# A change to a kernel

A Trainium2 kernel in raw Bass. Each change is traced through the code before it is run; then its result is given, and at the end why.

## The inputs

From the reference program:

~~~python
kernel_name = 'mk_conv_seq_d2_conv_nchw512_367a32'
~~~

The reference program's inputs, by name, type and shape:

~~~text
x: float32 [8, 512, 32, 32]
L0_conv_gn1_scale: float32 [512]
L0_conv_gn1_bias: float32 [512]
L0_conv_w_qkv: float32 [1536, 512]
L0_conv_b_qkv: float32 [1536]
L0_conv_w_proj: float32 [512, 512]
L0_conv_b_proj: float32 [512]
L0_conv_gn2_scale: float32 [512]
L0_conv_gn2_bias: float32 [512]
L1_conv_v_qkv: float32 [1536, 512]
L1_conv_g_qkv: float32 [1536]
L1_conv_v_out: float32 [512, 512]
L1_conv_g_out: float32 [512]
~~~

## The kernel

This version passes the check below. Parts that the changes do not touch are left out, as marked.

~~~python
import concourse.bass as bass
from concourse import mybir
from contextlib import ExitStack
B, C, N = 8, 512, 1024
HEADS = 8
CH = C // HEADS
P = 128
KB = C // P
NT = N // P
HALF = 512
PAIRS = HEADS // 2
UNITS0 = HEADS * 2
UNITS = UNITS0 + 2
STEPS0 = 4 * UNITS0
GN_EPS = 1e-5
RMS_EPS = 1e-4
RES = 2.0 ** -0.5
f32 = mybir.dt.float32
f32r = mybir.dt.float32r
ACT = mybir.ActivationFunctionType
ALU = mybir.AluOpType
AX = mybir.AxisListType
QK_STEPS = (5, 7, 8, 10)
def qk_part(step):
    if step % 16 in QK_STEPS and step < STEPS0 - 16:
        return 4 * (step // 16 + 1) + QK_STEPS.index(step % 16)
    return None
MOVED = [4 * pair for pair in range(PAIRS - 1)]
MOVED_SLOTS = [8 * u + s for u in MOVED for s in range(4, NT)]
def of_moved(step, table):
    unit = 4 * (step // 16)
    return [8 * unit + s for s in table.get(step % 16, ())] if unit in MOVED else []
def transposed(step):
    n = 2 * (step - LAG)
    return [m for m in (n, n + 1) if m >= 0 and m not in MOVED_SLOTS]
def valued(step):
    n = 2 * (step - LAG) - 2
    return [m for m in (n, n + 1) if m >= 0 and m not in MOVED_SLOTS]
SQUARES = {7: (4, 5), 8: (6, 7)}
MOVED_HI = {7: (4, 5), 8: (6, 7)}
MOVED_LO = {7: (4, 5), 9: (6, 7)}
MOVED_VALUES = {9: (4, 5), 10: (6, 7)}
def a_parts(step):
    return [divmod(i, 2) for i, at in enumerate(A_STEPS) if at == step]
def last_values(step):
    return {0: 4, 1: 5, 2: 6, 6: 7}.get(step)
A_STEPS = (47, 49, 51, 53, 57, 60)
BIG = [("qk", j) for j in range(4)] + [("v", i) for i in range(2)]
for _step in range(STEPS0):
    if qk_part(_step) is not None:
        BIG.append(("qk", qk_part(_step)))
    BIG.append(("s", _step))
BIG += [("proj", k) for k in range(KB)] + [("g", 1), ("g", 2)]
BIG += [("y", 0), ("y", 1), ("y", 2), ("y", 3), ("u", 0), ("u", 1), ("u", 2)]
BIG += [("u", s) for s in range(3, NT)] + [("s1", t) for t in range(NT)]
NBIG = len(BIG)
assert NBIG % 2 == 0
HI = [key for key in BIG if key[0] in ("v", "qk", "y", "u")]
SETUP_BIG = 3 * KB
BIG_BASE = SETUP_BIG
DVE_LINKS = 18
# ... lines 62 to 64 left out
GN_PER_BATCH = GN2_PARTS + 1
X_SCALE_STEPS = (50, 52, 54, 56)
LAG = 5
CREDIT = 1
QUARTERS = 4
EXCHANGE = QUARTERS * QUARTERS * 16
def build(nc, x, wv_t, wp_t, wqk_t, v_qkv, v_out, wo_t, vecs, consts, out):
    ctx = ExitStack()
    with ctx:
        def sb(name, shape, dt=f32):
            return ctx.enter_context(nc.sbuf_tensor(name, shape, dt))
        def ps(name, cols):
            return ctx.enter_context(nc.psum_tensor(name, [P, cols], f32))
        def sem(name):
            return ctx.enter_context(nc.semaphore(name))
        d_wv = nc.dram_tensor("d_wv", [P, 4096], f32)
        d_wp = nc.dram_tensor("d_wp", [P, 4096], f32)
        d_qk = nc.dram_tensor("d_qk", [PAIRS, P, 2048], f32)
        d_g = nc.dram_tensor("d_g", [P, 4096], f32)
        d_m = nc.dram_tensor("d_m", [P, 4096], f32)
        d_u = nc.dram_tensor("d_u", [P, 4096], f32)
        d_r = nc.dram_tensor("d_r", [N], f32)
        d_e = nc.dram_tensor("d_e", [P // QUARTERS, QUARTERS, KB, HALF], f32)
        X = sb("X", [P, KB, N])
        XA = sb("XA", [P, KB, N])
        HH = sb("HH", [P, KB, N], f32r)
        HL = sb("HL", [P, KB, N], f32r)
        VT = sb("VT", [P, NT, N], f32r)
        ST = sb("ST", [P, 10, N], f32r)
        PB = sb("PB", [P, 8, N])
        PT = sb("PT", [P, 4, 2, HALF], f32r)
        W = [sb("W0", [P, 4096], f32r), sb("W1", [P, 4096], f32r)]
        RB = sb("RB", [P, N])
# ... lines 98 to 117 left out
        PT1 = W[1][:, 2048:4096].rearrange("p (s h n) -> p s h n", s=2, h=2)
        def pt_slot(u, s):
            if u < UNITS0:
                return PT[:, s % 4, :, :]
            if s < 4:
                return PT[:, s, :, :]
            return ST[:, s, :].rearrange("p (h n) -> p h n", h=2) if s < 6 else PT1[:, s - 6, :, :]
        def v_heads(start, stop):
            return VT[:, start:stop, :].rearrange("p t n -> p (t n)").rearrange("p (q x d) -> p q x d", x=4, d=CH)
        def stack(kind, head):
            return ST[:, {"q": 0, "kh": 2, "kl": 4}[kind] + head, :]
        def unstacked(kind, part):
            return ST[:, 6 + 2 * kind + part, :]
        F = W[0][:, :].bitcast(f32).rearrange("p (q t n) -> p q t n", q=QUARTERS, t=KB)
        F0 = X[:, 0:2, :].rearrange("p a (b n) -> p (a b) n", n=HALF).rearrange("p q (t n) -> p q t n", t=KB)
        def squared(s):
            return X[:, 2 + (s - 4) // 2, HALF * (s % 2):HALF * (s % 2) + HALF]
        def made_count(b, n):
            return b * (8 * UNITS0 - len(MOVED_SLOTS)) + n + 1 - len([m for m in MOVED_SLOTS if m <= n])
        def squared_count(b, n):
            return b * len(MOVED_SLOTS) + MOVED_SLOTS.index(n) + 1
        def keys_by_turn(pair, half, row):
            if half and 4 * pair in MOVED:
                return row.rearrange("p (q r s) -> p s q r", q=QUARTERS, s=4)
            return row.rearrange("p (s q r) -> p s q r", q=QUARTERS, s=4)
        def turned(c, s):
            return PB[:, 4 * c + s // 2, HALF * (s % 2):HALF * (s % 2) + HALF]
        def out_bank(use):
            return (ops[0], ops[1], tps[0], tps[1])[use % 4]
        def by_quarter(row):
            return row.rearrange("p (q s r) -> p s q r", q=QUARTERS, s=NT)
        def gram_half(k, half):
            if k in (0, KB - 1):
                return (ops if k == 0 else tps)[half][:]
            return None
        def scaled(i):
            return PB[:, NT - 1, :] if i < NT - 1 else RB[:]
        def x1(part, k):
            return ST[:, 6 + 2 * part + k, :] if k < 2 else (HH, HL)[part][:, k, :]
        def y1(part, k):
            return (HH, HL)[part][:, k, :] if k < 2 else ST[:, 2 * part + k - 2, :]
        w_full = [w[:, :].rearrange("p (h k n) -> p h k n", h=2, k=KB) for w in W]
        def w_qk(pair):
            w = W[1 if pair < 2 else 0][:, 2048 * (pair % 2):2048 * (pair % 2) + 2048]
            return w.rearrange("p (h k n) -> p h k n", h=2, k=KB)
# ... lines 163 to 188 left out
        s_prod_lo = sem("prod_lo")
        s_stored_g = sem("stored_g")
        s_dve_step = sem("dve_step")
        s_expo_set = sem("s_expo_set")
        s_const_set = sem("const_set")
        s_x_next = sem("x_next")
        s_x_res = sem("x_res")
        s_ld_wv = sem("ld_wv")
        s_ld_wp = sem("ld_wp")
        s_ld_g = sem("ld_g")
        s_ld_m = sem("ld_m")
        s_ld_u = sem("ld_u")
        s_moved_out = sem("moved_out")
        s_moved = sem("moved")
        s_squared = sem("squared")
        s_values_read = sem("values_read")
        s_stack_a = sem("stack_a")
        s_stack_b = sem("stack_b")
        s_out_done = sem("out_done")
        s_big_full = sem("big_full")
        s_big_hi = sem("big_hi")
        s_v_full = sem("v_full")
        s_v_hi = sem("v_hi")
        s_v_ready = sem("v_ready")
        s_nat_ready = sem("nat_ready")
        s_t_full = sem("t_full")
        s_pt_hi = sem("pt_hi")
        s_pt_ready = sem("pt_ready")
        s_o_full = sem("o_full")
        s_row_max = sem("row_max")
        s_exp_done = sem("exp_done")
# ... lines 220 to 265 left out
        def each_batch(eng, body):
            with eng.Fori(0, B - 1) as b:
                body(b, False)
            body(B - 1, True)
        def w1_block(j, start=0, stop=HALF):
            return PB[:, j // 2, HALF * (j % 2) + start:HALF * (j % 2) + stop]
        def qk_part_of(tile, part):
            return tile.rearrange("p (k n) -> p k n", k=KB)[:, :, P * part:P * part + P]
        def wqk_stage(i):
            return XA[:, (2, 3, 0, 1)[i], :]
        def w1_parts(j):
            slot = (4, 5, 6, 7, 8, 9, 0, 1, 0, 1, 2, 3)[j]
            row = HH[:, slot, :] if slot < 4 else HL[:, slot - 4, :] if slot < 8 else ST[:, slot, :]
            return row[:, 0:HALF], row[:, HALF:N]
        def product_stage(i):
            return (ST[:, 4:8, :].rearrange("p a n -> p (a n)"), ST[:, 0:4, :].rearrange("p a n -> p (a n)"),
                    PT[:, :, :, :].rearrange("p a h n -> p (a h n)"))[i]
        def product_tile(i):
            k = i % KB
            if i // KB == 0:
                return big[k // 2][:, HALF * (k % 2):HALF * (k % 2) + HALF]
            if i // KB == 1:
                return (ops[0], ops[1], tps[0], tps[1])[k][:]
            return big[0][:, HALF * (k % 2):HALF * (k % 2) + HALF]
        def product_parts(i):
            k = i % KB
            if i // KB == 1:
                return [(slice(0, HALF), SCALE1)]
            if i // KB == 2:
                return [(slice(0, HALF), 1.0)]
            return [(slice(P * k, P * k + P), 1.0)] + ([(slice(P * k + P, HALF), 2.0)] if k < KB - 1 else [])
        def big_at(b, key):
            return BIG.index(key)
        def big_count(b, key):
            return BIG_BASE + b * NBIG + big_at(b, key) + 1
        def hi_count(b, key):
            return b * len(HI) + HI.index(key) + 1
        def own_wait(eng):
            eng.sem_inc(s_waited, 1)
        def src_x(b):
            return x[b].rearrange("(k p) n -> p k n", p=P)
        @block.sync
        def _(sp):
# ... lines 309 to 326 left out
            def store_qk(i, done):
                sp.dma_start(d_qk[i], VT[:, 2 * i:2 * i + 2, :].rearrange("p a n -> p (a n)").bitcast(f32)).then_inc(done, 16)
# ... lines 329 to 359 left out
            def move_quarters(b, u):
                if u:
                    sp.wait_ge(s_squared, squared_count(b, 8 * (u - 4) + NT - 1))
                    own_wait(sp)
                for t in range(KB):
                    sp.wait_ge(s_p_norm, b * 72 + 4 * u + t + 1)
                    own_wait(sp)
                    sp.dma_start(d_e.ap().rearrange("p q t n -> q p t n")[:, :, t, :], PB[:, t, HALF:N]).then_inc(s_moved_out, 16)
                sp.wait_ge(s_moved_out, (b * len(MOVED) + MOVED.index(u) + 1) * 16 * KB)
                own_wait(sp)
                for q in range(QUARTERS):
# ... lines 371 to 373 left out
            def body(b, last):
# ... lines 375 to 397 left out
                stack_head(b, 3, 0)
                sp.wait_ge(s_pt_ready, b * 144 + MOVED_SLOTS[-1] + 1)
                own_wait(sp)
                sp.dma_start(X[:], src_x(b)).then_inc(s_x_res, 16)
# ... lines 402 to 456 left out
        def _(pe):
            mm = nc.tensor.matmul
            def split_product(dst, stat, mov, ks):
                n, i = 3 * len(ks), 0
                for k in ks:
                    for sp_, mp_ in ((0, 0), (0, 1), (1, 0)):
                        last = mm(dst, stat(sp_, k), mov(mp_, k), start=(i == 0), stop=(i == n - 1))
                        i += 1
                return last
            def group_means(n, out_cols, rows, bias, done):
                pe.wait_ge(s_gn_mean, n)
                last = mm(out_cols, gavg[:], mv[:, rows, 0], start=True, stop=bias is None)
                if bias is not None:
                    last = mm(out_cols, gavg[:], bias, start=False, stop=True)
                last.then_inc(done, 1)
            def group_vars(n, out_cols, rows, done):
                mm(out_cols, gavg[:], mv[:, rows, 1], start=True, stop=False)
                pe.wait_ge(s_gn_var, n)
                mm(out_cols, gavg[:], dev[:, rows], start=False, stop=True).then_inc(done, 1)
# ... lines 476 to 506 left out
            def body(b, last_batch):
                def released(key):
                    i = big_at(b, key)
                    if i >= 2:
                        kind, k = BIG[i - 2]
                        reader, per = {"v": (s_v_ready, 6), "qk": (s_nat_ready, 16), "s": (s_exp_done, 72),
                                       "proj": (s_pr_ready, 4),
                                       "g": (s_prod_ready, 4),
                                       "y": (s_y_ready, 4), "u": (s_vp_ready, 8), "s1": (s_s1_ready, 8)}[kind]
                        pe.wait_ge(reader, b * per + k + 1)
                    return big[i % 2]
                pe.wait_ge(s_hn_ready, b * KB + KB)
                def project_v(i):
                    t = released(("v", i))
                    for s in (2 * i, 2 * i + 1):
                        last = split_product(t[:, HALF * (s % 2):HALF * (s % 2) + HALF],
                                             lambda h, k: (HH, HL)[h][:, k, P * s:P * s + P],
                                             lambda h, k: w_full[0][:, h, k, :], range(KB))
                    last.then_inc(s_big_full, 1)
                def project_last_v(s, ks=range(KB)):
                    if s == 4:
                        pe.wait_ge(s_y_out, b * 8 + CREDIT)
                    if s >= 6 and ks[0] == 0:
                        pe.wait_ge(s_v_ready, b * 6 + s - 3)
                    for k in ks:
                        for i, (hp, wp) in enumerate(((0, 0), (0, 1), (1, 0))):
                            last = mm(ops[s % 2][:], (HH, HL)[hp][:, k, P * s:P * s + P], w_full[0][:, wp, k, :],
                                      start=(k == 0 and i == 0), stop=(k == KB - 1 and i == 2))
                    if ks[-1] == KB - 1:
                        last.then_inc(s_v_full, 1)
                def project_qk(j):
                    pair, what, half = j // 4, j % 4 // 2, j % 2
                    if j % 4 == 0:
                        pe.wait_ge(ld_qk[pair], b * 16 + 16)
                    t = released(("qk", j))
                    cols = slice(HALF * half, HALF * half + HALF)
                    split_product(t[:, 0:HALF], lambda h, k: w_qk(pair)[:, h, k, P * what:P * what + P],
                                  lambda h, k: (HH, HL)[h][:, k, cols], range(KB)).then_inc(s_big_full, 1)
# ... lines 545 to 588 left out
                def out_block(t, o, half, k):
                    cols = slice(HALF * half, HALF * half + HALF)
                    for i, (wp, ap) in enumerate(((0, 0), (0, 1), (1, 0))):
                        last = mm(t[:, cols], w_full[1][:, wp, k, P * o:P * o + P], (HH, HL)[ap][:, k, cols],
                                  start=(k == 0 and i == 0), stop=(k == PAIRS - 1 and i == 2))
                    if half == 0 and k == PAIRS - 1:
                        last.then_inc(s_proj_half, 1)
                    return last
                def last_pair_ready(half):
                    pe.wait_ge(s_a_hi, b * 8 + 7 + half)
                    pe.wait_ge(s_a_lo_last, b * 2 + 1 + half)
# ... lines 600 to 637 left out
                def gn2_means(c):
                    rows = slice(2 * c, 2 * c + 2)
                    group_means(GN_PER_BATCH * b + 2 + c, tps[0][:, 0:2], rows, bp[:, rows], s_gn2_full)
                def gn2_vars(c):
                    group_vars(GN_PER_BATCH * b + 2 + c, tps[1][:, 0:2], slice(2 * c, 2 * c + 2), s_gn2_full)
# ... lines 643 to 670 left out
                def from_x1(t, k, slot, blocks):
                    for half in range(2):
                        cols = slice(HALF * half, HALF * half + HALF)
                        to = t[:, cols] if t is not None else gram_half(k, half)
                        for j in blocks:
                            for i, (wp, xp) in enumerate(((0, 0), (0, 1), (1, 0))):
                                last = mm(to, w_full[slot][:, wp, j, P * k:P * k + P], x1(xp, j)[:, cols],
                                          start=(j == 0 and i == 0), stop=(j == (k if slot == 0 else KB - 1) and i == 2))
                    return last
                def x1_block(j):
                    pe.wait_ge(s_xc_lo, b * KB + j + 1)
                def project_vp(s):
                    t = released(("u", s))
                    split_product(t[:, 0:HALF], lambda h, k: x1(h, k)[:, P * s:P * s + P],
                                  lambda h, k: w_full[0][:, h, k, :], range(KB)).then_inc(s_big_full, 1)
# ... lines 686 to 705 left out
                def project_y(k):
                    from_x1(released(("y", k)), k, 1, range(KB)).then_inc(s_big_full, 1)
# ... lines 708 to 723 left out
                def scores1(i):
                    t = released(("s1", i))
                    for half in range(2):
                        cols = slice(HALF * half, HALF * half + HALF)
                        last = split_product(t[:, cols], lambda h, k: y1(h, k)[:, P * i:P * i + P],
                                             lambda h, k: x1(h, k)[:, cols], range(KB))
                    last.then_inc(s_big_full, 1)
                def values1(c, e, s):
                    use = 4 * c + e
                    if s == 0:
                        if use >= 4:
                            pe.wait_ge(s_y_out, b * 8 + use - 3 + CREDIT)
                        elif use >= 2 and not last_batch:
                            pe.wait_ge(s_gn_veps, GN_PER_BATCH * (b + 1) + 1)
                    if e < 2:
                        pe.wait_ge(s_pt_ready, b * 144 + 8 * (UNITS0 + c) + s + 1)
                    ptb = pt_slot(UNITS0 + c, s)
                    for i, (vp, pp) in enumerate(((0, 0), (0, 1), (1, 0))):
                        col = HALF * vp + P * e
                        last = mm(out_bank(use)[:], VT[:, s, col:col + P], ptb[:, pp, :],
                                  start=(s == 0 and i == 0), stop=(s == 7 and i == 2))
                    if s == 7:
                        last.then_inc(s_o_full, 1)
# ... lines 747 to 749 left out
                for i in range(NT):
                    scores1(i)
                    if i == 5 and not last_batch:
                        group_means(GN_PER_BATCH * (b + 1) + 1, tps[0][:, 0:KB], every, None, s_gn1_full)
                    if i == 6 and not last_batch:
                        group_vars(GN_PER_BATCH * (b + 1) + 1, tps[1][:, 0:KB], every, s_gn1_full)
                pe.wait_ge(s_vp_ready, b * 8 + 8)
# ... lines 757 to 765 left out
        def _(act):
            act_fn = nc.scalar.activation
            def square_sums(n, src, col):
                if n > 1:
                    act.wait_ge(s_square_sum, n - 1)
                act_fn(RB[:, 0:HALF], src, ACT.Square, accum_out=ssq[:, col:col + 1]).then_inc(s_square_sum, 1)
            def product_hi(i):
                act.wait_ge(s_big_full, i + 1)
                if i == 0:
                    act.wait_ge(s_const_set, 1)
                for cols, factor in product_parts(i):
                    at = HALF * (i % KB)
                    last = act_fn(product_stage(i // KB)[:, at + cols.start:at + cols.stop], product_tile(i)[:, cols],
                                  ACT.Copy, scale=factor)
                last.then_inc(s_prod_hi, 1)
            def w1_hi(j):
                if j in (6, 7):
                    act.wait_ge(s_block_read, j - 5)
                act_fn(w1_parts(j)[0], w1_block(j), ACT.Copy, scale=wscale[:, j:j + 1]).then_inc(s_w_hi, 1)
            def wqk_hi(i):
                act.wait_ge(s_in_qk[i // 2], 32)
                for part, factor in ((0, SCALE0), (1, 1.0)):
                    last = act_fn(qk_part_of(VT[:, 2 * i, :], part), qk_part_of(wqk_stage(i), part),
                                  ACT.Copy, scale=factor)
                last.then_inc(s_split_hi, 1)
            for i in range(2):
# ... lines 792 to 813 left out
            act.wait_ge(s_in_l0, 32)
            act_fn(W[0][:, 0:2048], X[:, 0:2, :].rearrange("p a n -> p (a n)"), ACT.Copy).then_inc(s_split_hi, 1)
            act_fn(W[1][:, 0:2048], X[:, 2:4, :].rearrange("p a n -> p (a n)"), ACT.Copy).then_inc(s_split_hi, 1)
            for i in range(2 * KB):
                product_hi(i)
# ... lines 819 to 821 left out
            def norm_hi(n):
                for k in range(KB):
                    act.wait_ge(s_hn_f, n * 4 + k + 1)
                    act_fn(HH[:, k, :], XA[:, k, :], ACT.Copy).then_inc(s_hn_hi, 1)
            product_hi(2 * KB)
            norm_hi(0)
# ... lines 828 to 830 left out
            def body(b, last_batch):
                def full(key):
                    act.wait_ge(s_big_full, big_count(b, key))
                    return big[big_at(b, key) % 2]
                def v_hi(i):
                    t = full(("v", i))
                    act_fn(v_heads(2 * i, 2 * i + 2)[:, :, 0:4:3, :], t[:, :].rearrange("p (q x d) -> p q x d", x=2, d=CH), ACT.Copy)\
                        .then_inc(s_big_hi, 1)
                def last_v_hi(s):
                    act.wait_ge(s_v_full, b * 4 + s - 3)
                    act_fn(v_heads(s, s + 1)[:, :, 0:4:3, :], ops[s % 2][:].rearrange("p (q x d) -> p q x d", x=2, d=CH),
                           ACT.Copy).then_inc(s_v_hi, 1)
                def qk_hi(j):
                    t = full(("qk", j))
                    pair, what, half = j // 4, j % 4 // 2, j % 2
                    if pair:
                        act.wait_ge(s_stack_a, (b * PAIRS + pair) * 96)
                        act.wait_ge(s_stack_b, (b * PAIRS + pair) * 96)
                    to, of = unstacked(what, 0)[:, HALF * half:HALF * half + HALF], t[:, 0:HALF]
                    if what:
                        to, of = keys_by_turn(pair, half, to), of.rearrange("p (s q r) -> p s q r", q=QUARTERS, s=4)
                    act_fn(to, of, ACT.Identity,
                           bias=(bq, bk)[what][:, pair:pair + 1])\
                        .then_inc(s_big_hi, 1)
                def exps(u, tb):
                    t = full(("s", 4 * u + tb))
                    act.wait_ge(s_row_max, b * 64 + 4 * u + tb + 1)
                    i = 4 * (u % 2) + tb
                    if u - 2 in MOVED and tb == 0:
                        act.wait_ge(s_moved_out, (b * len(MOVED) + MOVED.index(u - 2) + 1) * 16 * KB)
                    act_fn(PB[:, i, :], t[:], ACT.Exp, bias=negmax[:, i:i + 1], accum_out=rowsum[:, i:i + 1])\
                        .then_inc(s_exp_done, 1)
                def pt_hi(u, s):
                    n = 8 * u + s
                    act.wait_ge(s_t_full, made_count(b, n))
                    act_fn(pt_slot(u, s)[:, 0, :], tps[n % 2][:], ACT.Copy).then_inc(s_pt_hi, 1)
                def moved_hi(n):
                    act.wait_ge(s_squared, squared_count(b, n))
                    act.wait_ge(s_values_read, b * len(MOVED_SLOTS) + MOVED_SLOTS.index(n) + 1)
                    act_fn(pt_slot(n // 8, n % 8)[:, 0, :], squared(n % 8), ACT.Copy).then_inc(s_pt_hi, 1)
                def corr(u, part):
                    if part == 0:
                        act.wait_ge(s_o_full, b * 24 + u + 1 + CREDIT)
                        if u:
                            act.wait_ge(s_a_done, b * 16 + u)
                    lo, to = ((64, 0), (0, 64))[u // 2 % 2]
                    if part == 0:
                        act_fn(RB[to:to + 64, 0:HALF], ops[u % 2][lo:lo + 64, :], ACT.Copy)
                    else:
                        act_fn(RB[to:to + 64, HALF:N], ops[u % 2][to:to + 64, :], ACT.Identity,
                               bias=bv[to:to + 64, u // 4:u // 4 + 1]).then_inc(s_corr_done, 1)
                def a_hi(pair, half):
                    act.wait_ge(s_a_done, b * 16 + 4 * pair + half + 3)
                    cols = slice(HALF * half, HALF * half + HALF)
                    act_fn(HH[:, pair, cols], XA[:, pair, cols], ACT.Copy).then_inc(s_a_hi, 1)
                act.wait_ge(s_stored_g, 16)
                for j in range(4):
                    qk_hi(j)
                act.wait_ge(s_stored_m, 16)
                act.wait_ge(s_nat_ready, b * 16 + 4)
                own_wait(act)
                for kind, what, part in (("q", 0, 1), ("kh", 1, 0), ("kl", 1, 1)):
                    nc.scalar.dma_start(stack(kind, 0)[64:128, :].bitcast(f32),
                                        unstacked(what, part)[0:64, :].bitcast(f32)).then_inc(s_stack_a, 16)
                act.wait_ge(s_stored_first, 32)
                act.wait_ge(s_stored_qk, 48)
                for i in range(2):
                    v_hi(i)
                act.wait_ge(s_stored_u, 16)
                for step in range(STEPS0 + LAG):
                    u, tb, n = step // 4, step % 4, 2 * (step - LAG)
                    if qk_part(step) is not None:
                        qk_hi(qk_part(step))
                    if n >= 0 and n not in MOVED_SLOTS:
                        pt_hi(n // 8, n % 8)
                        pt_hi(n // 8, n % 8 + 1)
                    if tb == 2 and u >= 2 and u - 2 not in MOVED:
                        corr(u - 2, 0)
                    if tb == 3 and u - 2 in MOVED:
                        corr(u - 2, 0)
                    if tb == 0 and u >= 3:
                        corr(u - 3, 1)
                    if step < STEPS0:
                        exps(u, tb)
                    if last_values(step):
                        last_v_hi(last_values(step))
                    for n in of_moved(step, MOVED_HI):
                        moved_hi(n)
                    for part in a_parts(step):
                        a_hi(*part)
                corr(UNITS0 - 1, 0)
                corr(UNITS0 - 1, 1)
                a_hi(3, 0)
                a_hi(3, 1)
                def out_f32(o):
                    t = full(("proj", o))
                    if o == 0:
                        act.wait_ge(s_a_lo, b * 6 + 6)
                        act.wait_ge(s_a_lo_last, b * 2 + 2)
                    for half in range(2):
                        act.wait_ge(s_pr_stats, b * 8 + 2 * o + half + 1)
                        cols = slice(HALF * half, HALF * half + HALF)
                        last = act_fn(XA[:, o, cols], t[:, cols], ACT.Identity, bias=bp[:, o:o + 1])
                    last.then_inc(s_pr_ready, 1)
                def xc_hi(k):
                    act.wait_ge(s_res_sum, b * KB + k + 1)
                    if k % 2 == 0:
                        act.wait_ge(s_coef_b, b * GN2_PARTS + k // 2 + 1)
                    if k == 0:
                        act.wait_ge(s_stack_a, (b + 1) * PAIRS * 96)
                        act.wait_ge(s_stack_b, (b + 1) * PAIRS * 96)
                    act_fn(x1(0, k), XA[:, k, :], ACT.Identity, bias=coefB[:, k:k + 1]).then_inc(s_xc_hi, 1)
                out_f32(0)
                out_f32(1)
# ... lines 945 to 950 left out
                for k in range(KB):
                    t = full(("y", k))
                    act_fn(y1(0, k), t[:], ACT.Copy).then_inc(s_big_hi, 1)
                act.wait_ge(s_r_col, b + 1)
                for s in range(NT):
                    t = full(("u", s))
                    act_fn(VT[:, s, 0:HALF], t[:, 0:HALF], ACT.Copy, scale=rcol[:, s:s + 1])\
                        .then_inc(s_big_hi, 1)
                def exps1(i):
                    act.wait_ge(s_neg_ready, b * 8 + i + 1)
                    act_fn(by_quarter(PB[:, i, :]), scaled(i).rearrange("p (s q r) -> p s q r", q=QUARTERS, s=NT),
                           ACT.Exp, bias=negmax[:, i:i + 1], scale=rcol[:, i:i + 1],
                           accum_out=rowsum[:, i:i + 1]).then_inc(s_exp_done, 1)
                def turned_hi(c, s):
                    act.wait_ge(s_e_ready, b * 16 + 8 * c + s + 1)
                    if c and s < 7:
                        act.wait_ge(s_slot_read, b * 7 + s + 1)
                    elif c:
                        act.wait_ge(s_o_full, b * 24 + UNITS0 + 4 + CREDIT)
                    act_fn(pt_slot(UNITS0 + c, s)[:, 0, :], turned(c, s), ACT.Copy).then_inc(s_pt_hi, 1)
                for i in range(7):
                    exps1(i)
# ... lines 973 to 975 left out
                for s in range(4, NT):
                    turned_hi(0, s)
                if not last_batch:
                    norm_hi(b + 1)
                for s in range(NT):
# ... lines 981 to 983 left out
        def _(pool):
# ... lines 985 to 992 left out
            def group_rstd(n, rows):
                pool.wait_ge(s_gn_veps, n)
                nc.gpsimd.tensor_tensor(rstd[:, rows], veps[:, rows], expo[:, 8 + rows.start:8 + rows.stop], ALU.pow)\
                  .then_inc(s_gn_rstd, 1)
            group_rstd(1, slice(0, KB))
            def body(b, last_batch):
                def normalise(n):
                    i = n % 8
                    pool.wait_ge(s_recip_done, b * 72 + n + 1)
                    own_wait(pool)
                    nc.gpsimd.tensor_scalar(PB[:, i, :], PB[:, i, :], rinv[:, i:i + 1], 1.0, ALU.mult, ALU.mult)\
                      .then_inc(s_p_norm, 1)
                def head_out(u):
                    pool.wait_ge(s_corr_done, b * 16 + u + 1)
                    pool.wait_ge(s_p_norm, b * 72 + min(4 * u + 12, 4 * UNITS0))
                    if u == UNITS0 - 2:
                        pool.wait_ge(s_a_lo, b * 6 + 6)
                    rows, pair, c = slice(64 * (u // 2 % 2), 64 * (u // 2 % 2) + 64), u // 4, u % 2
                    nc.gpsimd.tensor_tensor(XA[rows, pair, HALF * c:HALF * c + HALF], RB[rows, 0:HALF],
                                            RB[rows, HALF:N], ALU.add).then_inc(s_a_done, 1)
                    pool.wait_ge(s_a_done, b * 16 + u + 1)
                    own_wait(pool)
                def scale_x(k):
                    if k == 0:
                        pool.wait_ge(s_x_res, b * 16 + 16)
                        own_wait(pool)
                    nc.gpsimd.tensor_scalar(X[:, k, :], X[:, k, :], RES, 1.0, ALU.mult, ALU.mult)\
                      .then_inc(s_x_scaled, 1)
                def a_lo(pair, half):
                    pool.wait_ge(s_a_hi, b * 8 + 2 * pair + half + 1)
                    cols = slice(HALF * half, HALF * half + HALF)
                    nc.gpsimd.tensor_tensor(HL[:, pair, cols], XA[:, pair, cols], HH[:, pair, cols].bitcast(f32),
                                            ALU.subtract).then_inc(s_a_lo, 1)
                for n in range(4 * UNITS0):
                    normalise(n)
                    if n % 4 == 3 and n >= 8:
                        head_out(n // 4 - 2)
                    if n in X_SCALE_STEPS:
                        scale_x(X_SCALE_STEPS.index(n))
                    for part in a_parts(n):
                        a_lo(*part)
                head_out(UNITS0 - 2)
                head_out(UNITS0 - 1)
                for c in range(GN2_PARTS):
                    rows = slice(2 * c, 2 * c + 2)
# ... lines 1038 to 1055 left out
                for i in range(8):
# ... lines 1057 to 1060 left out
                    nc.gpsimd.tensor_scalar(negmax[:, i:i + 1], rowmax1[:, i:i + 1], rcol[:, i:i + 1], -1.0,
                                            ALU.mult, ALU.mult).then_inc(s_neg_ready, 1)
                    if i == 7 and not last_batch:
                        group_rstd(GN_PER_BATCH * (b + 1) + 1, slice(0, KB))
                    if i and i != 4:
# ... lines 1066 to 1069 left out
        def _(dve):
            V = nc.vector
            links = [0, 0]
            def link(instruction):
                instruction.then_inc(s_dve_step, 1)
                links[1] += 1
                dve.wait_ge(s_dve_step, links[0] + links[1])
# ... lines 1077 to 1081 left out
            def product_lo(i):
                dve.wait_ge(s_prod_hi, i + 1)
                for cols, factor in product_parts(i):
                    at = HALF * (i % KB)
                    stage = product_stage(i // KB)
                    last = V.scalar_tensor_tensor(stage[:, 2048 + at + cols.start:2048 + at + cols.stop],
                                                  product_tile(i)[:, cols], factor,
                                                  stage[:, at + cols.start:at + cols.stop].bitcast(f32),
                                                  ALU.mult, ALU.subtract)
                last.then_inc(s_prod_lo, 1)
            def w1_scale(n, rows):
                dve.wait_ge(s_norm_pow, n)
                V.tensor_tensor(wscale[:, rows], rnorm[:, rows], g_l1[:, rows], ALU.mult).then_inc(s_w_scale, 1)
                dve.wait_ge(s_w_scale, n)
            def w1_lo(n, j):
                dve.wait_ge(s_w_hi, n)
                hi, lo = w1_parts(j)
                V.scalar_tensor_tensor(lo, w1_block(j), wscale[:, j:j + 1], hi.bitcast(f32), ALU.mult, ALU.subtract)\
                 .then_inc(s_w_lo, 1)
            def wqk_lo(i):
                dve.wait_ge(s_split_hi, i + 1)
                for part, factor in ((0, SCALE0), (1, 1.0)):
                    last = V.scalar_tensor_tensor(qk_part_of(VT[:, 2 * i + 1, :], part),
                                                  qk_part_of(wqk_stage(i), part), factor,
                                                  qk_part_of(VT[:, 2 * i, :], part).bitcast(f32),
                                                  ALU.mult, ALU.subtract)
                last.then_inc(s_split_lo, 1)
# ... lines 1109 to 1128 left out
            def channel_stats(k):
                V.bn_stats(stats[:, k, 0:6], XA[:, k, 0:HALF])
                link(V.bn_stats(stats[:, k, 6:12], XA[:, k, HALF:N]))
                own_wait(dve)
                return V.bn_aggr(mv[:, k, :], stats[:, k, :])
            def group_dev(means, mean, rows):
                link(V.tensor_tensor(dev[:, rows], mean, means, ALU.subtract))
                V.tensor_copy(gmean[:, rows], means)
                V.tensor_tensor(dev[:, rows], dev[:, rows], dev[:, rows], ALU.mult).then_inc(s_gn_var, 1)
            def group_veps(variances, rows):
                V.tensor_scalar(veps[:, rows], variances, GN_EPS, None, ALU.add).then_inc(s_gn_veps, 1)
            def group_coefs(n, scale, bias, rows):
                dve.wait_ge(s_gn_rstd, n)
                link(V.tensor_tensor(coefA[:, rows], rstd[:, rows], scale[:, rows], ALU.mult))
                link(V.tensor_tensor(coefT[:, rows], gmean[:, rows], coefA[:, rows], ALU.mult))
                return V.tensor_tensor(coefB[:, rows], bias[:, rows], coefT[:, rows], ALU.subtract)
            every = slice(0, KB)
            def norm_f32():
                for k in range(KB):
                    V.tensor_scalar(XA[:, k, :], XA[:, k, :], coefA[:, k:k + 1], coefB[:, k:k + 1],
                                    ALU.mult, ALU.add).then_inc(s_hn_f, 1)
            def norm_lo(n, ks=range(KB)):
                for k in ks:
                    dve.wait_ge(s_hn_hi, n * 4 + k + 1)
                    V.tensor_tensor(HL[:, k, :], XA[:, k, :], HH[:, k, :].bitcast(f32), ALU.subtract)\
                     .then_inc(s_hn_ready, 1)
# ... lines 1155 to 1180 left out
            def body(b, last_batch):
                links[0], links[1] = links_before + b * DVE_LINKS, 0
                def at(key):
                    return big_count(b, key)
                def tile(key):
                    return big[big_at(b, key) % 2]
                def v_lo(i):
                    dve.wait_ge(s_big_hi, hi_count(b, ("v", i)))
                    v = v_heads(2 * i, 2 * i + 2)
                    V.tensor_tensor(v[:, :, 1:3, :], tile(("v", i))[:].rearrange("p (q x d) -> p q x d", x=2, d=CH),
                                    v[:, :, 0:4:3, :].bitcast(f32), ALU.subtract).then_inc(s_v_ready, 1)
                def last_v_lo(s):
                    dve.wait_ge(s_v_hi, b * 4 + s - 3)
                    v = v_heads(s, s + 1)
                    V.tensor_tensor(v[:, :, 1:3, :], ops[s % 2][:].rearrange("p (q x d) -> p q x d", x=2, d=CH),
                                    v[:, :, 0:4:3, :].bitcast(f32), ALU.subtract).then_inc(s_v_ready, 1)
                def qk_lo(j):
                    pair, what, half = j // 4, j % 4 // 2, j % 2
                    dve.wait_ge(s_big_hi, hi_count(b, ("qk", j)))
                    cols = slice(HALF * half, HALF * half + HALF)
                    to, of, hi = unstacked(what, 1)[:, cols], tile(("qk", j))[:, 0:HALF], unstacked(what, 0)[:, cols]
                    if what:
                        to, hi = keys_by_turn(pair, half, to), keys_by_turn(pair, half, hi)
                        of = of.rearrange("p (s q r) -> p s q r", q=QUARTERS, s=4)
                    V.scalar_tensor_tensor(to, of, (bq, bk)[what][:, pair:pair + 1], hi.bitcast(f32),
                                           ALU.add, ALU.subtract).then_inc(s_nat_ready, 1)
                def row_max(u, tb):
                    i = 4 * (u % 2) + tb
                    dve.wait_ge(s_big_full, at(("s", 4 * u + tb)))
                    V.tensor_reduce(negmax[:, i:i + 1], tile(("s", 4 * u + tb))[:], axis=AX.X, op=ALU.max,
                                    negate=True).then_inc(s_row_max, 1)
                def recip(u, tb):
                    i = 4 * (u % 2) + tb
                    dve.wait_ge(s_exp_done, b * 72 + 4 * u + tb + 1)
                    V.reciprocal(rinv[:, i:i + 1], rowsum[:, i:i + 1]).then_inc(s_recip_done, 1)
                def pt_lo(u, s):
                    n = 8 * u + s
                    dve.wait_ge(s_pt_hi, b * 144 + n + 1)
                    V.tensor_tensor(pt_slot(u, s)[:, 1, :], tps[n % 2][:], pt_slot(u, s)[:, 0, :].bitcast(f32),
                                    ALU.subtract).then_inc(s_pt_ready, 1)
                def square(n):
                    u, s = n // 8, n % 8
                    if s == 4:
                        dve.wait_ge(s_moved, (b * len(MOVED) + MOVED.index(u) + 1) * 16 * QUARTERS)
                    V.transpose(squared(s).rearrange("p (t q r) -> p t q r", t=KB, q=QUARTERS),
                                F0.rearrange("p q t (r s) -> p s t q r", s=4)[:, s - 4, :, :, :])\
                     .then_inc(s_squared, 1)
                def moved_lo(n):
                    dve.wait_ge(s_pt_hi, b * 144 + n + 1)
                    slot = pt_slot(n // 8, n % 8)
                    V.tensor_tensor(slot[:, 1, :], squared(n % 8), slot[:, 0, :].bitcast(f32), ALU.subtract)\
                     .then_inc(s_pt_ready, 1)
                for j in range(4):
                    qk_lo(j)
                for i in range(2):
                    v_lo(i)
                for step in range(STEPS0 + LAG):
                    u, tb, n = step // 4, step % 4, 2 * (step - LAG)
                    if qk_part(step) is not None:
                        qk_lo(qk_part(step))
                    if tb == 0 and 4 <= step <= STEPS0:
                        recip((step - 1) // 4, (step - 1) % 4)
                    if step < STEPS0:
                        row_max(u, tb)
                    if last_values(step - 1) and step <= 3:
                        last_v_lo(last_values(step - 1))
                    if 1 <= step < STEPS0 and tb:
                        recip((step - 1) // 4, (step - 1) % 4)
                    for m in of_moved(step, SQUARES):
                        square(m)
                    for m in of_moved(step, MOVED_LO):
                        moved_lo(m)
                    for m in transposed(step):
                        pt_lo(m // 8, m % 8)
                    if last_values(step) == NT - 1:
                        last_v_lo(NT - 1)
                for half in range(2):
                    dve.wait_ge(s_a_hi, b * 8 + 7 + half)
                    cols = slice(HALF * half, HALF * half + HALF)
                    V.tensor_tensor(HL[:, 3, cols], XA[:, 3, cols], HH[:, 3, cols].bitcast(f32), ALU.subtract)\
                     .then_inc(s_a_lo_last, 1)
                def out_stats(k):
                    dve.wait_ge(s_proj_half, b * 4 + k + 1)
                    V.bn_stats(stats[:, k, 0:6], tile(("proj", k))[:, 0:HALF]).then_inc(s_pr_stats, 1)
                    dve.wait_ge(s_big_full, at(("proj", k)))
                    V.bn_stats(stats[:, k, 6:12], tile(("proj", k))[:, HALF:N]).then_inc(s_pr_stats, 1)
                    dve.wait_ge(s_pr_stats, b * 8 + 2 * k + 2)
                    own_wait(dve)
                    last = V.bn_aggr(mv[:, k, :], stats[:, k, :])
                    if k % 2:
                        last.then_inc(s_gn_mean, 1)
                def gn2_mean(c):
                    rows = slice(2 * c, 2 * c + 2)
                    dve.wait_ge(s_gn_mean, GN_PER_BATCH * b + 2 + c)
                    link(V.tensor_tensor(cmean[:, rows], mv[:, rows, 0], bp[:, rows], ALU.add))
                def gn2_dev(c):
                    rows = slice(2 * c, 2 * c + 2)
                    dve.wait_ge(s_gn2_full, b * 2 * GN2_PARTS + 2 * c + 1)
                    group_dev(tps[0][:, 0:2], cmean[:, rows], rows)
                def gn2_veps(c):
                    dve.wait_ge(s_gn2_full, b * 2 * GN2_PARTS + 2 * c + 2)
                    group_veps(tps[1][:, 0:2], slice(2 * c, 2 * c + 2))
                def gn2_coefs(c):
                    group_coefs(GN_PER_BATCH * b + 2 + c, gs2, gb2, slice(2 * c, 2 * c + 2)).then_inc(s_coef_b, 1)
                def residual(k):
                    if k == 0:
                        dve.wait_ge(s_x_scaled, b * KB + KB)
                    dve.wait_ge(s_pr_ready, b * KB + k + 1)
                    V.scalar_tensor_tensor(XA[:, k, :], XA[:, k, :], coefA[:, k:k + 1], X[:, k, :],
                                           ALU.mult, ALU.add).then_inc(s_res_sum, 1)
                def xc_lo(k):
                    dve.wait_ge(s_xc_hi, b * KB + k + 1)
                    V.scalar_tensor_tensor(x1(1, k), XA[:, k, :], coefB[:, k:k + 1], x1(0, k).bitcast(f32),
                                           ALU.add, ALU.subtract).then_inc(s_xc_lo, 1)
# ... lines 1295 to 1330 left out
                def y_lo(k):
                    dve.wait_ge(s_big_hi, hi_count(b, ("y", k)))
                    V.tensor_tensor(y1(1, k), tile(("y", k))[:], y1(0, k).bitcast(f32), ALU.subtract)\
                     .then_inc(s_y_ready, 1)
                def vp_lo(s):
                    dve.wait_ge(s_big_hi, hi_count(b, ("u", s)))
                    V.scalar_tensor_tensor(VT[:, s, HALF:N], tile(("u", s))[:, 0:HALF], rcol[:, s:s + 1],
                                           VT[:, s, 0:HALF].bitcast(f32), ALU.mult, ALU.subtract)\
                     .then_inc(s_vp_ready, 1)
# ... lines 1340 to 1357 left out
                def scaled_max(i):
                    dve.wait_ge(s_big_full, at(("s1", i)))
                    if i == 0:
                        dve.wait_ge(s_r_row, b * 16 + 16)
                    else:
                        dve.wait_ge(s_exp_done, b * 72 + 64 + i)
                    own_wait(dve)
                    V.tensor_tensor_reduce(out=scaled(i), in0=tile(("s1", i))[:], in1=RB[:], scale=1.0,
                                           scalar=NEG, op0=ALU.mult, op1=ALU.max,
                                           accum_out=rowmax1[:, i:i + 1]).then_inc(s_s1_ready, 1)
                def recip1(i):
                    dve.wait_ge(s_exp_done, b * 72 + 64 + i + 1)
                    V.reciprocal(rinv[:, i:i + 1], rowsum[:, i:i + 1]).then_inc(s_recip_done, 1)
                def layer_out(j):
                    c, e = j // 4, j % 4
                    dve.wait_ge(s_o_full, b * 24 + UNITS0 + j + 1 + CREDIT)
                    xs = X[:, e, HALF * c:HALF * c + HALF]
                    V.scalar_tensor_tensor(xs, out_bank(j)[:], wscale[:, 12 + e:13 + e], xs, ALU.mult, ALU.add)\
                     .then_inc(s_y_out, 1)
                for i in range(4):
                    scaled_max(i)
                    if i:
                        recip1(i - 1)
                    if not last_batch:
                        if i == 0:
                            dve.wait_ge(s_x_next, (b + 1) * 16)
                        last = channel_stats(i)
                if not last_batch:
                    last.then_inc(s_gn_mean, 1)
                recip1(3)
                def turn(c, s):
                    if s == 0:
                        dve.wait_ge(s_exchanged, (2 * b + c + 1) * EXCHANGE)
                    V.transpose(turned(c, s).rearrange("p (t q r) -> p t q r", t=KB, q=QUARTERS),
                                F[:, :, :, 32 * s:32 * s + 32].rearrange("p q t r -> p t q r")).then_inc(s_e_ready, 1)
                def turned_lo(c, s):
                    dve.wait_ge(s_pt_hi, b * 144 + 8 * (UNITS0 + c) + s + 1)
                    slot = pt_slot(UNITS0 + c, s)
                    V.tensor_tensor(slot[:, 1, :], turned(c, s), slot[:, 0, :].bitcast(f32), ALU.subtract)\
                     .then_inc(s_pt_ready, 1)
                scaled_max(4)
                recip1(4)
                scaled_max(5)
                recip1(5)
                if not last_batch:
                    dve.wait_ge(s_gn_mean, GN_PER_BATCH * (b + 1) + 1)
                    dve.wait_ge(s_gn1_full, b * 2 + 1)
                    group_dev(tps[0][:, 0:KB], mv[:, :, 0], every)
                scaled_max(6)
                turn(0, 0)
                turn(0, 1)
                turn(0, 2)
                recip1(6)
                turn(0, 3)
                if not last_batch:
                    dve.wait_ge(s_gn1_full, b * 2 + 2)
                    group_veps(tps[1][:, 0:KB], every)
# ... lines 1415 to 1425 left out
                for s in range(5, NT):
                    turned_lo(0, s)
                if not last_batch:
                    group_coefs(GN_PER_BATCH * (b + 1) + 1, gs1, gb1, every).then_inc(s_dve_step, 1)
                    links[1] += 1
# ... lines 1431 to 1445 left out
                layer_out(5)
                if not last_batch:
                    norm_lo(b + 1)
                layer_out(6)
                layer_out(7)
                if not last_batch:
                    assert links[1] == DVE_LINKS, links[1]
            each_batch(dve, body)
NEG = -3.0e38
def kernel(**inputs):
# ... lines 1456 to 1460 left out
    def blocks(w_t, cols):
        return np.ascontiguousarray(w_t.reshape(KB, P, cols).transpose(1, 0, 2).reshape(P, KB * cols))
    def columns(v):
        return v.reshape(-1, P).T
# ... lines 1465 to 1483 left out
    aps = [nc.dram_tensor(k, v.shape, f32, kind="ExternalInput").ap() for k, v in arrays.items()]
    out = nc.dram_tensor("out", (B, C, N), f32, kind="ExternalOutput").ap()
# ... lines 1486 to 1489 left out
~~~

## The check

Each version is built for the chip and then run in the instruction-level simulator with its race detector on. The run must end, and the outputs must be finite and agree with the reference within bounds. A version can fail by a data race, a semaphore race, a deadlock, NaN or inf, wrong values, a read of memory that it has not written, or a refusal by the build. The simulator fills memory that was never written with NaN and refuses most reads of bytes that still belong to an earlier tile. The race detector takes semaphore waits and drains, with what follows from them, as order. Queue order serves between TensorE's matmuls and transposes, except in the row-tile case below; on another engine it does not order a compute instruction's write after an earlier compute instruction's read, whatever the distance. It also counts as data races, when nothing orders them, two engines on one PSUM bank and 32-partition quadrant, reads included; two matmuls from different row tiles of one tiling mode into one bank and quadrant; and two Pool instructions in which different Q7 cores both read or both write the same 16 partitions, the cores being counted from each operand's start partition. A wait on an engine's compute instruction covers its earlier compute instructions. Most reads of SBUF or PSUM bytes last written under another tensor's name are refused, padding included.

## Change 1, to the kernel above

~~~diff
--- before.py
+++ after.py
@@ -36,8 +36,7 @@
 def valued(step):
     n = 2 * (step - LAG) - 2
     return [m for m in (n, n + 1) if m >= 0 and m not in MOVED_SLOTS]
-SQUARES = {7: (4, 5), 8: (6, 7)}
-MOVED_HI = {7: (4, 5), 8: (6, 7)}
+SQUARES_FIRST, SQUARES_LAST = {7: (4, 5)}, {9: (6, 7)}
 MOVED_LO = {7: (4, 5), 9: (6, 7)}
 MOVED_VALUES = {9: (4, 5), 10: (6, 7)}
 def a_parts(step):
@@ -134,6 +133,8 @@
             return X[:, 2 + (s - 4) // 2, HALF * (s % 2):HALF * (s % 2) + HALF]
         def made_count(b, n):
             return b * (8 * UNITS0 - len(MOVED_SLOTS)) + n + 1 - len([m for m in MOVED_SLOTS if m <= n])
+        def pt_hi_count(b, n):
+            return b * (8 * UNITS - len(MOVED_SLOTS)) + n + 1 - len([m for m in MOVED_SLOTS if m <= n])
         def squared_count(b, n):
             return b * len(MOVED_SLOTS) + MOVED_SLOTS.index(n) + 1
         def keys_by_turn(pair, half, row):
@@ -201,6 +202,7 @@
         s_moved_out = sem("moved_out")
         s_moved = sem("moved")
         s_squared = sem("squared")
+        s_moved_hi = sem("moved_hi")
         s_values_read = sem("values_read")
         s_stack_a = sem("stack_a")
         s_stack_b = sem("stack_b")
@@ -867,7 +869,7 @@
                 def moved_hi(n):
                     act.wait_ge(s_squared, squared_count(b, n))
                     act.wait_ge(s_values_read, b * len(MOVED_SLOTS) + MOVED_SLOTS.index(n) + 1)
-                    act_fn(pt_slot(n // 8, n % 8)[:, 0, :], squared(n % 8), ACT.Copy).then_inc(s_pt_hi, 1)
+                    act_fn(pt_slot(n // 8, n % 8)[:, 0, :], squared(n % 8), ACT.Copy).then_inc(s_moved_hi, 1)
                 def corr(u, part):
                     if part == 0:
                         act.wait_ge(s_o_full, b * 24 + u + 1 + CREDIT)
@@ -901,9 +903,10 @@
                     u, tb, n = step // 4, step % 4, 2 * (step - LAG)
                     if qk_part(step) is not None:
                         qk_hi(qk_part(step))
-                    if n >= 0 and n not in MOVED_SLOTS:
-                        pt_hi(n // 8, n % 8)
-                        pt_hi(n // 8, n % 8 + 1)
+                    for m in of_moved(step, SQUARES_FIRST):
+                        moved_hi(m)
+                    for m in transposed(step):
+                        pt_hi(m // 8, m % 8)
                     if tb == 2 and u >= 2 and u - 2 not in MOVED:
                         corr(u - 2, 0)
                     if tb == 3 and u - 2 in MOVED:
@@ -914,8 +917,8 @@
                         exps(u, tb)
                     if last_values(step):
                         last_v_hi(last_values(step))
-                    for n in of_moved(step, MOVED_HI):
-                        moved_hi(n)
+                    for m in of_moved(step, SQUARES_LAST):
+                        moved_hi(m)
                     for part in a_parts(step):
                         a_hi(*part)
                 corr(UNITS0 - 1, 0)
@@ -1215,7 +1218,7 @@
                     V.reciprocal(rinv[:, i:i + 1], rowsum[:, i:i + 1]).then_inc(s_recip_done, 1)
                 def pt_lo(u, s):
                     n = 8 * u + s
-                    dve.wait_ge(s_pt_hi, b * 144 + n + 1)
+                    dve.wait_ge(s_pt_hi, pt_hi_count(b, n))
                     V.tensor_tensor(pt_slot(u, s)[:, 1, :], tps[n % 2][:], pt_slot(u, s)[:, 0, :].bitcast(f32),
                                     ALU.subtract).then_inc(s_pt_ready, 1)
                 def square(n):
@@ -1226,7 +1229,7 @@
                                 F0.rearrange("p q t (r s) -> p s t q r", s=4)[:, s - 4, :, :, :])\
                      .then_inc(s_squared, 1)
                 def moved_lo(n):
-                    dve.wait_ge(s_pt_hi, b * 144 + n + 1)
+                    dve.wait_ge(s_moved_hi, squared_count(b, n))
                     slot = pt_slot(n // 8, n % 8)
                     V.tensor_tensor(slot[:, 1, :], squared(n % 8), slot[:, 0, :].bitcast(f32), ALU.subtract)\
                      .then_inc(s_pt_ready, 1)
@@ -1236,6 +1239,8 @@
                     v_lo(i)
                 for step in range(STEPS0 + LAG):
                     u, tb, n = step // 4, step % 4, 2 * (step - LAG)
+                    for m in of_moved(step, SQUARES_FIRST):
+                        square(m)
                     if qk_part(step) is not None:
                         qk_lo(qk_part(step))
                     if tb == 0 and 4 <= step <= STEPS0:
@@ -1246,7 +1251,7 @@
                         last_v_lo(last_values(step - 1))
                     if 1 <= step < STEPS0 and tb:
                         recip((step - 1) // 4, (step - 1) % 4)
-                    for m in of_moved(step, SQUARES):
+                    for m in of_moved(step, SQUARES_LAST):
                         square(m)
                     for m in of_moved(step, MOVED_LO):
                         moved_lo(m)
@@ -1391,7 +1396,7 @@
                     V.transpose(turned(c, s).rearrange("p (t q r) -> p t q r", t=KB, q=QUARTERS),
                                 F[:, :, :, 32 * s:32 * s + 32].rearrange("p q t r -> p t q r")).then_inc(s_e_ready, 1)
                 def turned_lo(c, s):
-                    dve.wait_ge(s_pt_hi, b * 144 + 8 * (UNITS0 + c) + s + 1)
+                    dve.wait_ge(s_pt_hi, pt_hi_count(b, 8 * (UNITS0 + c) + s))
                     slot = pt_slot(UNITS0 + c, s)
                     V.tensor_tensor(slot[:, 1, :], turned(c, s), slot[:, 0, :].bitcast(f32), ALU.subtract)\
                      .then_inc(s_pt_ready, 1)
~~~

### Trace

1. Hunks in order.
 (a) `SQUARES`/`MOVED_HI` become `SQUARES_FIRST = {7: (4, 5)}` and `SQUARES_LAST = {9: (6, 7)}`.
 (b) New `pt_hi_count`.
 (c) New semaphore `s_moved_hi`.
 (d) `moved_hi` increments `s_moved_hi` instead of `s_pt_hi`.
 (e) In the Scalar loop, slots 4, 5 move ahead of `pt_hi` at step 7, and `pt_hi` loops over `transposed(step)`.
 (f) Slots 6, 7 come after `exps` at step 9.
 (g) `pt_lo` waits for `pt_hi_count`.
 (h) `moved_lo` waits on `s_moved_hi`.
 (i) In the Vector loop, `square(4)`, `square(5)` go to the start of step 7.
 (j) Squares 6, 7 go to step 9.
 (k) `turned_lo` waits for `pt_hi_count`.
 Memory touched: `X[:, 2:4]`, `F0` in `X[:, 0:2]`, `PT`, `tps`, and through `turned_lo` also `PB`, `ST` and `W[1]`.

2. Table values. `MOVED` is [0, 4, 8], so `MOVED_SLOTS` is 4–7, 36–39, 68–71 (12 slots). `of_moved` yields slots 4, 5 at step 7, slots 36, 37 at step 23 and slots 68, 69 at step 39. Step 55 belongs to unit 12, which is not in `MOVED`, so it yields none. `transposed(7)` (4, 5) and `transposed(8)` (6, 7) are empty; `transposed(9)` is 8, 9; `transposed(68)` is 126, 127. The new `pt_hi` loop calls the same slots as the old condition.

3. Does `s_pt_hi` still match? Per batch, the Scalar engine makes 128 - 12 = 116 increments in `pt_hi` and 16 in `turned_hi`, 132 in all. `8 * UNITS - len(MOVED_SLOTS)` is 144 - 12 = 132. For n = 3 the count is 4; for n = 8 it is 9 - 4 = 5, the fifth `pt_hi`. For n = 40 it is 41 - 8 = 33, and 40 - 8 = 32 slots precede it. For n = 127 it is 116. `turned_lo(0, 0)` waits for 129 - 12 = 117, and `turned_lo(1, 7)` for 132. Batch 1 starts at 132. All agree.

4. Does `s_moved_hi` match? `squared_count(b, n)` is `b * 12 + index + 1`. The Scalar order is 4, 5 (step 7), 6, 7 (step 9), 36, 37 and so on, which is index order. `moved_lo(6)` waits for 3 and gets it from `moved_hi(6)`. Only one engine increments the semaphore and it is never cleared, so no other increment can meet the wait.

5. Does `s_pt_ready` keep slot order? `MOVED_LO` is unchanged: 4, 5 at step 7; 6, 7 at step 9 ahead of `pt_lo(8)`, `pt_lo(9)`. The increments remain in the order of n, so readers that use `b * 144 + n + 1` keep their meaning.

6. Step 7 liveness. Vector: `square(4)` waits for `s_moved` at 64, then come `qk_lo(5)`, `row_max`, `recip`, `moved_lo(4)`. `s_moved` comes from the four DMAs after `s_p_norm` reaches 4, that is `normalise(3)`, which needs `recip(0, 3)`, issued at step 4. For unit 4 it needs `recip(4, 3)` at step 20 and, on Pool before it, `head_out(1)`, fed by `corr(1, 1)` at Scalar step 16. Both precede step 23. Scalar: `qk_hi(5)`, then `moved_hi(4)`, which waits for `s_squared` at 1 and `s_values_read` at 1. `square(4)` does not wait for `qk_hi(5)`, so there is no cycle here. `valued(6)` is 0, 1, and those products need `s_pt_ready` only from Vector step 5. The increments of `s_values_read` are in left-out lines.

7. Could the earlier stall block the sync queue? Work before `move_quarters` is partly left out. A stack for pair 1 needs key parts made at steps 8 and 10, and the old `square(4)` at step 7 already blocked those, so such work cannot stand before `move_quarters(0)`. Only a wait on `qk_lo(5)` itself could be newly caught. `stack` rows belong to pair 0 at that time, which makes such a wait implausible.

8. Step 9 liveness, printed part. Scalar: `pt_hi(8)`, `pt_hi(9)`, `exps(9)`, `moved_hi(6)`, `moved_hi(7)`. Vector: `row_max(9)`, `recip(8)`, `square(6)`, `square(7)`, `moved_lo(6)`, `moved_lo(7)`, `pt_lo(8)`, `pt_lo(9)`. `exps(9)` needs `row_max(9)`; `moved_hi(6)` needs `square(6)`; `moved_lo(6)` needs `moved_hi(6)`. Each edge leads back to something already issued.

9. The new inversion is that `pt_hi(8)` now precedes `moved_hi(6)`. `pt_hi(8)` waits for `s_t_full` at `made_count(b, 8)` = 5. What does the transpose of slot 8 wait for before overwriting `tps[0]`? The last actual reader is `pt_lo(2)`, count 3 of `s_pt_ready`. If that line instead waits for `n - 1` = 7, it needs `moved_lo(6)`, then `moved_hi(6)`, which stands behind `pt_hi(8)`: a cycle. The old order, with `moved_hi(6)` at step 8, would have hidden it. The body of `transposes` is left out, so this stays possible but not shown.

10. PT reuse. `pt_hi(8)` writes `PT[:, 0]`, the slot that slot 4 used. Its only tie to the products of slot 4 is `s_t_full`, so those products must be issued ahead of transpose 8 on TensorE; the skill's PSUM page has matmuls start and complete in program order. They need only `moved_lo(4)` and `moved_lo(5)`, from step 7, so neither the cycle nor the hazard comes from them. Slots 6, 7 are valued at step 10 and `pt_hi(10)` follows at Scalar step 10; `moved_lo(6)` is then already issued behind satisfiable waits.

11. WAR on `X`. `square(36)` overwrites `X[:, 2]`, read by `moved_hi(4)` and `moved_lo(4)`. Vector waited on `s_moved_hi` before `moved_lo(4)`, covering the Scalar read. The Vector read needs a semaphore: `s_moved` for unit 4 follows `s_p_norm`, which follows `s_recip_done` from step 20, later in the queue than `moved_lo(7)` at step 9. `square(38)` at step 25 is covered too. `F0` is refilled after `s_squared` counts slot 7, a wait that now simply arrives later.

12. Reload of `X`: `s_pt_ready` at 72 means `moved_lo(71)`, which itself waited for `moved_hi(71)`. Both readers are closed. `square(4)` in batch b + 1 still stands behind `s_moved`.

13. RAW and operand rules. `moved_lo` reads the hi half only after `s_moved_hi`, and `squared` is its own earlier write, closed because `moved_hi` waited for `s_squared` and is itself waited on. No operand, dtype or shape is new; only one semaphore is added.

14. Weighing. Every count closes, and the printed dependencies contain no cycle or unordered pair. The riskiest change is `pt_hi(8)` ahead of `moved_hi(6)`: `made_count` and `pt_hi_count` close the counts, while the release of `tps` lies in an unseen line. If anything fails first, it would be a deadlock there in batch 0 at step 9. The forecast is a pass, with that reservation.

Verdict before the run: it passes the check (chance of passing: 66 in 100).

### Result

The version passed the check. It also gave the right result on a Trainium2 chip.

## Why change 1 passed

A near version failed with a data race:

~~~text
RaceCondition: Single-core race (core 0)
READ(X) without proper synchronization with prior op WRITE(X) which is DVE instruction #117, but this READ is only synchronized with DVE instructions through #114.
Prior Instruction I-10114 : DVE StreamTranspose out=[dt.float32@X_set+3072:[[4096, 128], [1, 512]]] in=[dt.float32@X_set+2:[[4096, 128], [128, 4], [512, 4], [4, 32]]]  update:S[squared]++1
Current Instruction I-10119 : DVE TensorTensor wait:S[pt_hi]>=R[DVE_tmp_10116] out=[dt.float32r@PT_set+2560:[[4096, 128], [1, 512]]] in=[dt.float32@X_set+3072:[[4096, 128], [1, 512]], dt.float32@PT_set+2048:[[4096, 128], [1, 512]]] op=AluOpType.subtract  update:S[pt_ready]++1
~~~

From that version to this one (the hunks that bear on the fault; one other is left out):

~~~diff
--- before.py
+++ after.py
@@ -134,4 +134,6 @@
         def made_count(b, n):
             return b * (8 * UNITS0 - len(MOVED_SLOTS)) + n + 1 - len([m for m in MOVED_SLOTS if m <= n])
+        def pt_hi_count(b, n):
+            return b * (8 * UNITS - len(MOVED_SLOTS)) + n + 1 - len([m for m in MOVED_SLOTS if m <= n])
         def squared_count(b, n):
             return b * len(MOVED_SLOTS) + MOVED_SLOTS.index(n) + 1
@@ -201,4 +203,5 @@
         s_moved = sem("moved")
         s_squared = sem("squared")
+        s_moved_hi = sem("moved_hi")
         s_values_read = sem("values_read")
         s_stack_a = sem("stack_a")
@@ -867,5 +870,5 @@
                     act.wait_ge(s_squared, squared_count(b, n))
                     act.wait_ge(s_values_read, b * len(MOVED_SLOTS) + MOVED_SLOTS.index(n) + 1)
-                    act_fn(pt_slot(n // 8, n % 8)[:, 0, :], squared(n % 8), ACT.Copy).then_inc(s_pt_hi, 1)
+                    act_fn(pt_slot(n // 8, n % 8)[:, 0, :], squared(n % 8), ACT.Copy).then_inc(s_moved_hi, 1)
                 def corr(u, part):
                     if part == 0:
@@ -1216,5 +1219,5 @@
                 def pt_lo(u, s):
                     n = 8 * u + s
-                    dve.wait_ge(s_pt_hi, b * 144 + n + 1)
+                    dve.wait_ge(s_pt_hi, pt_hi_count(b, n))
                     V.tensor_tensor(pt_slot(u, s)[:, 1, :], tps[n % 2][:], pt_slot(u, s)[:, 0, :].bitcast(f32),
                                     ALU.subtract).then_inc(s_pt_ready, 1)
@@ -1227,5 +1230,5 @@
                      .then_inc(s_squared, 1)
                 def moved_lo(n):
-                    dve.wait_ge(s_pt_hi, b * 144 + n + 1)
+                    dve.wait_ge(s_moved_hi, squared_count(b, n))
                     slot = pt_slot(n // 8, n % 8)
                     V.tensor_tensor(slot[:, 1, :], squared(n % 8), slot[:, 0, :].bitcast(f32), ALU.subtract)\
~~~

The easiest place to break is step 9. Scalar issues `pt_hi(8)`, `pt_hi(9)` and only then `moved_hi(6)`, `moved_hi(7)`, so completions no longer follow slot order.

In the near version all of these raised `s_pt_hi`, and `moved_lo(6)` waited for `b * 144 + n + 1`, which is 7 in batch 0. The increments run: slots 0–3 give 4, slots 4 and 5 give 6, and `pt_hi(8)` gives 7. That wait could therefore pass without `moved_hi(6)`, whose `act.wait_ge(s_squared, ...)` was the only link back to `square(6)`.

The message fits slot 6: `X_set+3072` is `X[:, 3, 0:512]`, and the output `PT_set+2560` is the low half of `PT[:, 2]`. It names the transpose's write and the subtract's read, both on DVE. The Trainium skill's Vector engine page says that a same-engine read-after-write needs more than the DRAIN. The same early wait also left the high half of `PT[:, 2]` unordered with Scalar's write; the message does not name that pair.

Here `moved_hi` raises `s_moved_hi`, and `dve.wait_ge(s_moved_hi, squared_count(b, n))` is 3 for slot 6, which only `moved_hi(6)` supplies. `pt_hi_count` removes the 12 moved slots from the other count. In the starting kernel `moved_hi(6)` came at step 8, before `pt_hi(8)`, so slot order held.

The trace in hindsight. The forecast was right. Steps 3, 4 and 13 decided it: the recounted totals (116 + 16 = 132), the separate semaphore in index order, and the chain from `square` through `moved_hi` to `moved_lo`.

Step 7 is false where it says "Only a wait on `qk_lo(5)` itself could be newly caught": `row_max(1, 3)` and `recip(1, 2)` of step 7 now also stand behind `square(4)`.

Steps 6, 7, 9 and 10 leaned on left-out lines. Step 9's possible deadlock over the release of `tps[0]` was a guess; the pass settles it, and step 7's doubt about the sync queue. Step 9 saw the inversion of `pt_hi(8)` and `moved_hi(6)`, but the last step tied its danger to that deadlock rather than to a shared count.

To carry over. When a change reorders two kinds of work that raise one semaphore, list the increments in their new issue order and check that each wait's number is still supplied by the instruction it stands for. If an instruction issued before that one supplies it instead, the order carried through that instruction, even between two operations on the same Vector queue, is lost.
